# A change to a kernel

A Trainium2 kernel in Tile for eight cores. Each change is traced through the code before it is run; then its result is given, and at the end why.

## The inputs

From the reference program:

~~~python
kernel_name = 'mk_seq_preln_d1_jaxref_r8_c805de'
~~~

The reference program's inputs, by name, type and shape, before any split over the cores:

~~~text
L0_attn_x: bfloat16 [8, 512, 128]
L0_attn_ln0_g: bfloat16 [128]
L0_attn_ln0_b: bfloat16 [128]
L0_attn_ln1_g: bfloat16 [128]
L0_attn_ln1_b: bfloat16 [128]
L0_attn_time_decay: bfloat16 [128]
L0_attn_time_first: bfloat16 [128]
L0_attn_tm_k: bfloat16 [128]
L0_attn_tm_v: bfloat16 [128]
L0_attn_tm_r: bfloat16 [128]
L0_attn_Wk: bfloat16 [128, 128]
L0_attn_Wv: bfloat16 [128, 128]
L0_attn_Wr: bfloat16 [128, 128]
L0_attn_Wo: bfloat16 [128, 128]
L0_attn_cm_k: bfloat16 [128]
L0_attn_cm_r: bfloat16 [128]
L0_attn_Wck: bfloat16 [128, 512]
L0_attn_Wcv: bfloat16 [512, 128]
L0_attn_Wcr: bfloat16 [128, 128]
L0_ffn_ln1_g: bfloat16 [128]
L0_ffn_ln1_b: bfloat16 [128]
L0_ffn_ln2_g: bfloat16 [128]
L0_ffn_ln2_b: bfloat16 [128]
L0_ffn_Wq: bfloat16 [128, 128]
L0_ffn_Wk: bfloat16 [128, 128]
L0_ffn_Wv: bfloat16 [128, 128]
L0_ffn_Wo: bfloat16 [128, 128]
L0_ffn_Wg: bfloat16 [128, 8]
L0_ffn_W1: bfloat16 [8, 128, 512]
L0_ffn_b1: bfloat16 [8, 512]
L0_ffn_W2: bfloat16 [8, 512, 128]
L0_ffn_b2: bfloat16 [8, 128]
~~~

## The kernel

This version passes the check below. Lines that stand in the diff are not repeated here, as marked.

~~~python
import concourse.bass as bass
import concourse.tile as tile
from concourse import mybir
from concourse.masks import make_identity
from concourse.libnrt import PhysicalAddress, get_dma_mask_from_physical, logical_to_physical_core_id
F32 = mybir.dt.float32
BF = mybir.dt.bfloat16
HF = mybir.dt.float16
ACT = mybir.ActivationFunctionType
ALU = mybir.AluOpType
T, C, FF, E, H = 512, 128, 512, 8, 16
EPS = 1e-5
SHIFT = 40.0
def input_shard_spec():
    return {"L0_attn_x": (("core_a", "core_b", "hbm"), None, None)}
def kernel(tc, ins, outs):
    nc = tc.nc
    V, S, G, P = nc.vector, nc.scalar, nc.gpsimd, nc.tensor
    A = lambda n: ins["L0_attn_" + n]
    Fn = lambda n: ins["L0_ffn_" + n]
    out = outs[0]
    with tc.sbuf_pool(name="w", bufs=1) as wp, tc.sbuf_pool(name="a", bufs=1) as ap:
        def wt(shape, dt=BF, name=None):
            return wp.tile(shape, dt, name=name)
        def at(shape, dt=BF, name=None):
            return ap.tile(shape, dt, name=name)
        S.preload_act_table_set("natural_log_exp_and_others")
        xtok = at([128, 4, 128], BF, "xtok")
        names = [("a", "ln0_g"), ("a", "ln0_b"), ("a", "tm_k"), ("a", "tm_v"), ("a", "tm_r"),
                 ("a", "time_decay"), ("a", "time_first")]
        names2 = [("a", "ln1_g"), ("a", "ln1_b"), ("a", "cm_k"), ("a", "cm_r"),
                  ("f", "ln1_g"), ("f", "ln1_b"), ("f", "ln2_g"), ("f", "ln2_b")]
        NV, NV2 = len(names), len(names2)
# ... lines 34 to 40 stand in the diff
        make_identity(nc, ident[:])
        def load(name, src, shape, eng):
            t = wt(shape, BF, name)
            eng.dma_start(out=t[:], in_=src)
            return t
        wk = load("wk", A("Wk")[:], [128, 128], nc.scalar)
        wv = load("wv", A("Wv")[:], [128, 128], nc.sync)
        wr = load("wr", A("Wr")[:], [128, 128], nc.sync)
        wo = load("wo", A("Wo")[:], [128, 128], G)
        for i in range(NV2):
            (nc.sync if i % 2 else G).dma_start(out=vrow2[i:i + 1, :], in_=src[names2[i]][:].unsqueeze(0))
        wck = load("wck", A("Wck")[:], [128, 512], nc.sync)
        wcr = load("wcr", A("Wcr")[:], [128, 128], G)
        wcv = load("wcv", A("Wcv")[:].rearrange("(c p) d -> p c d", p=128), [128, 4, 128], nc.sync)
        fq = load("fq", Fn("Wq")[:], [128, 128], nc.sync)
        fk = load("fk", Fn("Wk")[:], [128, 128], nc.sync)
        fv = load("fv", Fn("Wv")[:], [128, 128], nc.sync)
        fo = load("fo", Fn("Wo")[:], [128, 128], nc.sync)
        fg = load("fg", Fn("Wg")[:], [128, 8], nc.sync)
        b2 = load("b2", Fn("b2")[:], [8, 128], nc.sync)
        b1r = load("b1r", Fn("b1")[:].rearrange("e (c p) -> (e c) p", p=128), [32, 128], nc.sync)
# ... lines 62 to 76 stand in the diff
        vec2 = wt([128, 8], F32, "vec2")
        hm = wt([128, 4], F32, "hm")
        b1t = wt([128, 32], F32, "b1t")
        ctxT = at([128, 512], HF, "ctxT")
# ... lines 81 to 109 stand in the diff
                V.bn_stats(out=st0[:, n, :], in_=xtok[:, n, :])
            for n in range(4):
                V.bn_aggr(out=mv0[:, n, :], in_=st0[:, n, :])
            lr0 = at([128, 2, 4], F32, "lr0")
            r0 = at([128, 2, 4], F32, "r0")
# ... lines 115 to 405 stand in the diff
                    if rank:
                        pa = PhysicalAddress.from_phys(phys[0], node_id=arm.node_id_4)
                        cc.remote_dma(every[:, rank, fs], yo[:, fs], remote_sem=cc.sems[f], pid=pa.pnc,
                                      routing_id=pa.rid,
                                      dma_engine_mask=get_dma_mask_from_physical(phys[rank], phys[0]))
                    else:
                        if f == 0:
# ... lines 413 to 418 stand in the diff
~~~

## The check

Each version is built for the chip and then run in the instruction-level simulator with its race detector on. The run must end, and the outputs must be finite and agree with the reference within bounds. A version can fail by a data race, a semaphore race, a deadlock, NaN or inf, wrong values, a read of memory that it has not written, or a refusal by the build. The simulator fills memory that was never written with NaN and refuses most reads of bytes that still belong to an earlier tile. Tile gives a tile its slot at its first write; tiles of one tag take their slots in the order in which the code first writes them, while other ready work may be reordered; a deadlock over slots is found when the kernel is built. The race detector takes semaphore waits and drains, with what follows from them, as order. Queue order serves between TensorE's matmuls and transposes, except in the row-tile case below; on another engine it does not order a compute instruction's write after an earlier compute instruction's read, whatever the distance. It also counts as data races, when nothing orders them, two engines on one PSUM bank and 32-partition quadrant, reads included; two matmuls from different row tiles of one tiling mode into one bank and quadrant; and two Pool instructions in which different Q7 cores both read or both write the same 16 partitions, the cores being counted from each operand's start partition. A wait on an engine's compute instruction covers its earlier compute instructions. Most reads of SBUF or PSUM bytes last written under another tensor's name are refused, padding included.

## Change 1, to the kernel above

~~~diff
--- before.py
+++ after.py
@@ -34,7 +34,7 @@
         vrow = wt([NV, 128], BF, "vrow")
         vrow2 = wt([NV2, 128], BF, "vrow2")
         src = {sn: (A(sn[1]) if sn[0] == "a" else Fn(sn[1])) for sn in names + names2}
-        nc.sync.dma_start(out=xtok[:], in_=A("x")[0].rearrange("(p n) c -> p n c", p=128))
+        nc.sync.dma_start(out=xtok[:].rearrange("p (f k) c -> p f k c", f=2), in_=A("x")[0].rearrange("(f p k) c -> p f k c", f=2, k=2))
         for i in range(NV):
             (nc.sync if i % 2 else nc.scalar).dma_start(out=vrow[i:i + 1, :], in_=src[names[i]][:].unsqueeze(0))
         ident = wt([128, 128], BF, "ident")
@@ -62,15 +62,15 @@
         w1 = load("w1", Fn("W1")[:].rearrange("e d f -> d e f"), [128, 8, 512], nc.sync)
         w2 = load("w2", Fn("W2")[:].rearrange("e (c p) d -> p e c d", p=128), [128, 8, 4, 128], nc.sync)
         identh = wt([128, 128], HF, "identh")
-        V.tensor_copy(out=identh[:], in_=ident[:])
         cm = wt([128, 128], BF, "cm")
         jm = wt([128, 128], BF, "jm")
         G.memset(jm[:], 1.0 / 128)
-        V.tensor_tensor(out=cm[:], in0=ident[:], in1=jm[:], op=ALU.subtract)
         eps1 = wt([128, 1], F32, "eps1")
         G.memset(eps1[:], EPS)
         eps2 = wt([128, 1], F32, "eps2")
         G.memset(eps2[:], EPS * EPS)
+        c30 = wt([128, 1], F32, "c30")
+        G.memset(c30[:], 30.0)
         every = at([128, 8, 512], BF, "every")
         G.memset(every[:], 0.0)
         vec = wt([128, 8], F32, "vec")
@@ -81,29 +81,12 @@
         xmT = at([128, 512], HF, "xmT")
         xl2 = at([128, 512], HF, "xl2")
         qT = at([128, 512], HF, "qT")
+        kf = at([128, 512], HF, "kf")
         km = at([128, 4, 512], HF, "km")
         vaug = at([128, 4, 16, 9], HF, "vaug")
         with tc.psum_pool(name="pm", bufs=8) as pm:
             def ps(shape=(128, 512), dt=F32):
                 return pm.tile(list(shape), dt, name="ps")
-            V.tensor_reduce(out=hm[:], in_=ident[:].rearrange("p (g j d) -> p j g d", g=4, j=4),
-                            axis=mybir.AxisListType.XY, op=ALU.add)
-            def stats(xc, tag):
-                sq = at([128, 512], BF, "sq" + tag)
-                S.activation(out=sq[:], in_=xc[:], func=ACT.Square)
-                var = ps()
-                P.matmul(var[:], lhsT=jm[:], rhs=sq[:], start=True, stop=True)
-                return var
-            def rstd(var, tag, scale, epst):
-                lv = at([128, 512], F32, "lv" + tag)
-                S.activation(out=lv[:], in_=var[:], func=ACT.Ln, bias=epst[:], scale=scale)
-                r = at([128, 512], F32, "rs" + tag)
-                S.activation(out=r[:], in_=lv[:], func=ACT.Exp, scale=-0.5)
-                return r
-            def affine(dst, xc, r, g, b, tag):
-                xh = at([128, 512], HF, "xh" + tag)
-                V.tensor_tensor(out=xh[:], in0=xc[:], in1=r[:], op=ALU.mult)
-                V.tensor_scalar(out=dst, in0=xh[:], scalar1=g, scalar2=b, op0=ALU.mult, op1=ALU.add)
             st0 = at([128, 4, 6], F32, "st0")
             mv0 = at([128, 4, 2], F32, "mv0")
             for n in range(4):
@@ -115,291 +98,359 @@
             S.activation(out=lr0[:, 0, :], in_=mv0[:, :, 1], func=ACT.Ln, bias=eps2[:], scale=1.0 + EPS)
             S.activation(out=lr0[:, 1, :], in_=mv0[:, :, 1], func=ACT.Ln, bias=eps1[:], scale=1.0)
             S.activation(out=r0[:], in_=lr0[:], func=ACT.Exp, scale=-0.5)
-            xbt = at([128, 4, 128], HF, "xbt")
-            xlt = at([128, 4, 128], HF, "xlt")
-            px = ps((128, 4, 128), HF)
-            for n in range(4):
-                V.tensor_scalar(out=xbt[:, n, :], in0=xtok[:, n, :], scalar1=mv0[:, n, 0:1],
-                                scalar2=r0[:, 0, n:n + 1], op0=ALU.subtract, op1=ALU.mult)
-                P.transpose(px[:, n, :], xbt[:, n, :], identh[:])
+            V.tensor_copy(out=identh[:], in_=ident[:])
             pv = ps((128, 8), BF)
             P.transpose(pv[:, :NV], vrow[:], ident[:NV, :NV])
             V.tensor_copy(out=vec[:, :NV], in_=pv[:, :NV])
             col = {sn: vec[:, i:i + 1] for i, sn in enumerate(names)}
             col.update({sn: vec2[:, i:i + 1] for i, sn in enumerate(names2)})
+            xbt = at([128, 4, 128], HF, "xbt")
+            xlt = at([128, 4, 128], HF, "xlt")
             xa = at([128, 514], HF, "xa")
             G.memset(xa[:, 0:2], 0.0)
-            V.tensor_scalar(out=xa[:, 2:514].rearrange("c (p n) -> c n p", n=4), in0=px[:],
-                            scalar1=col[("a", "ln0_g")], scalar2=col[("a", "ln0_b")], op0=ALU.mult, op1=ALU.add)
+            for f in range(2):
+                px = ps((128, 2, 128), HF)
+                for k in range(2):
+                    n = 2 * f + k
+                    V.tensor_scalar(out=xbt[:, n, :], in0=xtok[:, n, :], scalar1=mv0[:, n, 0:1],
+                                    scalar2=r0[:, 0, n:n + 1], op0=ALU.subtract, op1=ALU.mult)
+                    P.transpose(px[:, k, :], xbt[:, n, :], identh[:])
+                V.tensor_scalar(out=xa[:, 2 + 256 * f:258 + 256 * f].rearrange("c (p k) -> c k p", k=2), in0=px[:],
+                                scalar1=col[("a", "ln0_g")], scalar2=col[("a", "ln0_b")], op0=ALU.mult, op1=ALU.add)
+            def mixw(w, t, n, tag, eng):
+                wa = wt([128, n], HF, "wa" + tag)
+                wb = wt([128, n], HF, "wb" + tag)
+                eng.tensor_scalar(out=wa[:], in0=w[:], scalar1=t, scalar2=None, op0=ALU.mult)
+                eng.tensor_tensor(out=wb[:], in0=w[:], in1=wa[:], op=ALU.subtract)
+                return wa, wb
+            dw = wt([128, 1], F32, "dw")
+            S.activation(out=dw[:], in_=col[("a", "time_decay")], func=ACT.Exp)
+            V.tensor_scalar(out=dw[:], in0=dw[:], scalar1=-1.0, scalar2=None, op0=ALU.mult)
+            wka, wkb = mixw(wk, col[("a", "tm_k")], 128, "k", V)
+            wva, wvb = mixw(wv, col[("a", "tm_v")], 128, "v", G)
+            wra, wrb = mixw(wr, col[("a", "tm_r")], 128, "r", G)
+            def hv(t, f, o=0):
+                return t[:, o + 256 * f:o + 256 * f + 256]
+            def mix2(wa, wb, x, f, pt):
+                P.matmul(pt, lhsT=wa, rhs=hv(x, f, 2), start=True, stop=False)
+                P.matmul(pt, lhsT=wb, rhs=hv(x, f, 1), start=False, stop=True)
+            pp = at([128, 512], F32, "pp")
+            ar = at([128, 4, 512], HF, "ar")
+            gg = at([128, 512], F32, "gg")
+            G.memset(ar[:, 0, 0:1], 0.0)
+            G.memset(gg[:, 0:1], 0.0)
+            ku = at([128, 512], F32, "ku")
+            e1 = at([128, 512], F32, "e1")
+            e2 = at([128, 512], HF, "e2")
+            ff = at([128, 2, 512], HF, "ff")
+            vb = at([128, 512], HF, "vb")
+            sr = at([128, 512], F32, "sr")
+            srh = at([128, 512], HF, "srh")
+            ab = at([128, 2, 514], HF, "ab")
+            G.memset(ab[:, :, 0:2], 0.0)
+            ev = at([128, 512], HF, "ev")
+            fv2 = at([128, 512], HF, "fv2")
+            den = at([128, 512], HF, "den")
+            ld = at([128, 512], F32, "ld")
+            rd = at([128, 512], HF, "rd")
+            num = at([128, 512], HF, "num")
+            rwkv = at([128, 512], HF, "rwkv")
+            kp, vp, rp = [None] * 2, [None] * 2, [None] * 2
+            HH = range(2)
+            for f in HH:
+                kp[f] = ps((128, 256))
+                mix2(wka[:], wkb[:], xa, f, kp[f][:])
+                V.tensor_tensor_scan(out=hv(pp, f), data0=dw[:].broadcast_to([128, 256]), data1=kp[f][:],
+                                     initial=-1e38 if f == 0 else pp[:, 255:256], op0=ALU.add, op1=ALU.max)
+                lo = 1 if f == 0 else 256
+                hi = 256 * f + 256
+                S.activation(out=hv(ku, f), in_=kp[f][:], func=ACT.Identity, bias=col[("a", "time_first")])
+                V.scalar_tensor_tensor(out=ar[:, 0, lo:hi], in0=pp[:, lo - 1:hi - 1], scalar=dw[:], in1=pp[:, lo:hi],
+                                       op0=ALU.add, op1=ALU.subtract)
+                S.activation(out=hv(e1, f), in_=hv(ar[:, 0, :], f), func=ACT.Exp)
+                V.tensor_tensor(out=hv(ar[:, 1, :], f), in0=kp[f][:], in1=hv(pp, f), op=ALU.subtract)
+                S.activation(out=hv(e2, f), in_=hv(ar[:, 1, :], f), func=ACT.Exp)
+                G.tensor_tensor(out=gg[:, lo:hi], in0=ku[:, lo:hi], in1=pp[:, lo - 1:hi - 1], op=ALU.subtract)
+                vp[f] = ps((128, 256))
+                mix2(wva[:], wvb[:], xa, f, vp[f][:])
+                S.activation(out=hv(vb, f), in_=vp[f][:], func=ACT.Copy)
+                V.tensor_tensor_scan(out=hv(ab[:, 1, :], f, 2), data0=hv(e1, f), data1=hv(e2, f),
+                                     initial=0.0 if f == 0 else ab[:, 1, 257:258], op0=ALU.mult, op1=ALU.add)
+                V.tensor_tensor(out=hv(ev, f), in0=hv(e2, f), in1=hv(vb, f), op=ALU.mult)
+                V.tensor_tensor_scan(out=hv(ab[:, 0, :], f, 2), data0=hv(e1, f), data1=hv(ev, f),
+                                     initial=0.0 if f == 0 else ab[:, 0, 257:258], op0=ALU.mult, op1=ALU.add)
+                V.tensor_scalar(out=hv(ar[:, 2, :], f), in0=hv(gg, f), scalar1=-1.0, scalar2=0.0, op0=ALU.mult, op1=ALU.min)
+                V.tensor_scalar(out=hv(ar[:, 3, :], f), in0=hv(gg, f), scalar1=0.0, scalar2=None, op0=ALU.min)
+                fsl = slice(256 * f, hi)
+                S.activation(out=ff[:, :, fsl], in_=ar[:, 2:4, fsl], func=ACT.Exp)
+                G.tensor_tensor(out=hv(fv2, f), in0=ff[:, 1, fsl], in1=hv(vb, f), op=ALU.mult)
+                V.tensor_tensor(out=hv(den, f), in0=ff[:, 0, fsl], in1=hv(ab[:, 1, :], f, 1), op=ALU.mult)
+                V.tensor_tensor(out=hv(den, f), in0=hv(den, f), in1=ff[:, 1, fsl], op=ALU.add)
+                S.activation(out=hv(ld, f), in_=hv(den, f), func=ACT.Ln)
+                S.activation(out=hv(rd, f), in_=hv(ld, f), func=ACT.Exp, scale=-1.0)
+                rp[f] = ps((128, 256))
+                mix2(wra[:], wrb[:], xa, f, rp[f][:])
+                S.activation(out=hv(sr, f), in_=rp[f][:], func=ACT.Relu, bias=c30[:])
+                S.activation(out=hv(sr, f), in_=hv(sr, f), func=ACT.Exp, scale=-1.0, bias=c30[:])
+                S.activation(out=hv(sr, f), in_=hv(sr, f), func=ACT.Ln, bias=1.0)
+                S.activation(out=hv(srh, f), in_=hv(sr, f), func=ACT.Exp, scale=-1.0)
+                V.tensor_tensor(out=hv(num, f), in0=ff[:, 0, fsl], in1=hv(ab[:, 0, :], f, 1), op=ALU.mult)
+                V.tensor_tensor(out=hv(num, f), in0=hv(num, f), in1=hv(fv2, f), op=ALU.add)
+                V.tensor_tensor(out=hv(num, f), in0=hv(num, f), in1=hv(srh, f), op=ALU.mult)
+                V.tensor_tensor(out=hv(rwkv, f), in0=hv(num, f), in1=hv(rd, f), op=ALU.mult)
             for n in range(4):
                 G.tensor_scalar(out=xlt[:, n, :], in0=xtok[:, n, :], scalar1=mv0[:, n, 0:1],
                                 scalar2=r0[:, 1, n:n + 1], op0=ALU.subtract, op1=ALU.mult)
-            def mixw(w, t, n, tag):
-                wa = wt([128, n], HF, "wa" + tag)
-                wb = wt([128, n], HF, "wb" + tag)
-                G.tensor_scalar(out=wa[:], in0=w[:], scalar1=t, scalar2=None, op0=ALU.mult)
-                G.tensor_tensor(out=wb[:], in0=w[:], in1=wa[:], op=ALU.subtract)
-                return wa, wb
-            wka, wkb = mixw(wk, col[("a", "tm_k")], 128, "k")
-            wva, wvb = mixw(wv, col[("a", "tm_v")], 128, "v")
-            wra, wrb = mixw(wr, col[("a", "tm_r")], 128, "r")
             pv2 = ps((128, 8), BF)
             P.transpose(pv2[:], vrow2[:], ident[:NV2, :NV2])
             V.tensor_copy(out=vec2[:], in_=pv2[:])
-            wcka, wckb = mixw(wck, col[("a", "cm_k")], 512, "ck")
-            wcra, wcrb = mixw(wcr, col[("a", "cm_r")], 128, "cr")
             wom = wt([128, 1], F32, "wom")
             V.tensor_reduce(out=wom[:], in_=wo[:], axis=mybir.AxisListType.X, op=ALU.add)
             V.tensor_scalar(out=wom[:], in0=wom[:], scalar1=-1.0 / 128, scalar2=None, op0=ALU.mult)
             woc = wt([128, 128], HF, "woc")
             V.tensor_scalar(out=woc[:], in0=wo[:], scalar1=wom[:], scalar2=None, op0=ALU.add)
-            dw = wt([128, 1], F32, "dw")
-            S.activation(out=dw[:], in_=col[("a", "time_decay")], func=ACT.Exp)
-            V.tensor_scalar(out=dw[:], in0=dw[:], scalar1=-1.0, scalar2=None, op0=ALU.mult)
-            def mix2(wa, wb, x, pt):
-                P.matmul(pt, lhsT=wa, rhs=x[:, 2:514], start=True, stop=False)
-                P.matmul(pt, lhsT=wb, rhs=x[:, 1:513], start=False, stop=True)
-            kp, vp, rp = ps(), ps(), ps()
-            mix2(wka[:], wkb[:], xa, kp[:])
-            mix2(wva[:], wvb[:], xa, vp[:])
-            mix2(wra[:], wrb[:], xa, rp[:])
-            pp = at([128, 512], F32, "pp")
-            ar = at([128, 4, 512], HF, "ar")
-            gg = at([128, 512], HF, "gg")
-            G.memset(ar[:, 0, 0:1], 0.0)
-            G.memset(gg[:, 0:1], 0.0)
-            V.tensor_tensor_scan(out=pp[:], data0=dw[:].broadcast_to([128, 512]), data1=kp[:],
-                                 initial=-1e38, op0=ALU.add, op1=ALU.max)
-            V.scalar_tensor_tensor(out=ar[:, 0, 1:512], in0=pp[:, 0:511], scalar=dw[:], in1=pp[:, 1:512],
-                                   op0=ALU.add, op1=ALU.subtract)
-            V.tensor_tensor(out=ar[:, 1, :], in0=kp[:], in1=pp[:], op=ALU.subtract)
-            e1 = at([128, 512], F32, "e1")
-            e2 = at([128, 512], HF, "e2")
-            S.activation(out=e1[:], in_=ar[:, 0, :], func=ACT.Exp)
-            S.activation(out=e2[:], in_=ar[:, 1, :], func=ACT.Exp)
-            V.scalar_tensor_tensor(out=gg[:, 1:512], in0=kp[:, 1:512], scalar=col[("a", "time_first")],
-                                   in1=pp[:, 0:511], op0=ALU.add, op1=ALU.subtract)
-            V.tensor_scalar(out=ar[:, 2, :], in0=gg[:], scalar1=-1.0, scalar2=0.0, op0=ALU.mult, op1=ALU.min)
-            V.tensor_scalar(out=ar[:, 3, :], in0=gg[:], scalar1=0.0, scalar2=None, op0=ALU.min)
-            ff = at([128, 2, 512], HF, "ff")
-            S.activation(out=ff[:], in_=ar[:, 2:4, :], func=ACT.Exp)
-            vb = at([128, 512], HF, "vb")
-            S.activation(out=vb[:], in_=vp[:], func=ACT.Copy)
-            er = at([128, 512], F32, "er")
-            S.activation(out=er[:], in_=rp[:], func=ACT.Exp, scale=-1.0)
-            sr = at([128, 512], F32, "sr")
-            V.tensor_scalar(out=sr[:], in0=er[:], scalar1=1e13, scalar2=1.0, op0=ALU.min, op1=ALU.add)
-            ab = at([128, 2, 514], HF, "ab")
-            G.memset(ab[:, :, 0:2], 0.0)
-            V.tensor_tensor_scan(out=ab[:, 1, 2:514], data0=e1[:], data1=e2[:], initial=0.0, op0=ALU.mult, op1=ALU.add)
-            ev = at([128, 512], HF, "ev")
-            V.tensor_tensor(out=ev[:], in0=e2[:], in1=vb[:], op=ALU.mult)
-            V.tensor_tensor_scan(out=ab[:, 0, 2:514], data0=e1[:], data1=ev[:], initial=0.0, op0=ALU.mult, op1=ALU.add)
-            den = at([128, 512], HF, "den")
-            V.tensor_tensor(out=den[:], in0=ff[:, 0, :], in1=ab[:, 1, 1:513], op=ALU.mult)
-            V.tensor_tensor(out=den[:], in0=den[:], in1=ff[:, 1, :], op=ALU.add)
-            dsr = at([128, 512], F32, "dsr")
-            V.tensor_tensor(out=dsr[:], in0=den[:], in1=sr[:], op=ALU.mult)
-            ld = at([128, 512], F32, "ld")
-            S.activation(out=ld[:], in_=dsr[:], func=ACT.Ln)
-            rd = at([128, 512], F32, "rd")
-            S.activation(out=rd[:], in_=ld[:], func=ACT.Exp, scale=-1.0)
-            num = at([128, 512], HF, "num")
-            fv2 = at([128, 512], HF, "fv2")
-            V.tensor_tensor(out=fv2[:], in0=ff[:, 1, :], in1=vb[:], op=ALU.mult)
-            V.tensor_tensor(out=num[:], in0=ff[:, 0, :], in1=ab[:, 0, 1:513], op=ALU.mult)
-            V.tensor_tensor(out=num[:], in0=num[:], in1=fv2[:], op=ALU.add)
-            rwkv = at([128, 512], HF, "rwkv")
-            V.tensor_tensor(out=rwkv[:], in0=num[:], in1=rd[:], op=ALU.mult)
-            x1c = ps()
-            P.matmul(x1c[:], lhsT=woc[:], rhs=rwkv[:], start=True, stop=False)
-            xx1 = ps()
-            P.matmul(xx1[:], lhsT=wo[:], rhs=rwkv[:], start=True, stop=False)
-            for n in range(4):
-                tv = lambda t: t[:].rearrange("c (p n) -> c n p", n=4)[:, n, :]
-                P.matmul(tv(x1c), lhsT=xlt[:, n, :], rhs=identh[:], start=False, stop=(n == 3))
-            for n in range(4):
-                P.matmul(tv(xx1), lhsT=xlt[:, n, :], rhs=identh[:], start=False, stop=False)
-                P.matmul(tv(xx1), lhsT=xtok[:, n, :], rhs=ident[:], start=False, stop=(n == 3))
-            xx1s = at([128, 512], F32, "xx1s")
-            S.activation(out=xx1s[:], in_=xx1[:], func=ACT.Copy)
-            var1 = stats(x1c, "1")
-            r1 = rstd(var1, "1", 1.0, eps1)
+            wcra, wcrb = mixw(wcr, col[("a", "cm_r")], 128, "cr", G)
+            wcka, wckb = mixw(wck, col[("a", "cm_k")], 512, "ck", G)
+            V.tensor_reduce(out=hm[:], in_=ident[:].rearrange("p (g j d) -> p j g d", g=4, j=4),
+                            axis=mybir.AxisListType.XY, op=ALU.add)
+            V.tensor_tensor(out=cm[:], in0=ident[:], in1=jm[:], op=ALU.subtract)
+            sq = at([128, 512], BF, "sq")
+            lv = at([128, 512], F32, "lv")
+            rs = at([128, 2, 512], F32, "rs")
+            xh = at([128, 512], HF, "xh")
             xcm = at([128, 514], HF, "xcm")
             G.memset(xcm[:, 0:2], 0.0)
-            affine(xcm[:, 2:514], x1c, r1, col[("a", "ln1_g")], col[("a", "ln1_b")], "1")
-            rrp = ps()
-            mix2(wcra[:], wcrb[:], xcm, rrp[:])
-            er2 = at([128, 512], F32, "er2")
-            S.activation(out=er2[:], in_=rrp[:], func=ACT.Exp, scale=-1.0)
-            V.tensor_scalar(out=er2[:], in0=er2[:], scalar1=1e13, scalar2=1.0, op0=ALU.min, op1=ALU.add)
-            S.activation(out=er2[:], in_=er2[:], func=ACT.Ln)
+            s2 = at([128, 512], F32, "s2")
             sg = at([128, 512], HF, "sg")
-            S.activation(out=sg[:], in_=er2[:], func=ACT.Exp, scale=-1.0)
-            kv = ps()
             kk = at([128, 4, 512], HF, "kk")
-            for c in range(4):
-                kc = ps()
-                mix2(wcka[:, c * 128:(c + 1) * 128], wckb[:, c * 128:(c + 1) * 128], xcm, kc[:])
-                if c % 2 == 0:
-                    S.activation(out=kk[:, c, :], in_=kc[:], func=ACT.Relu)
-                    V.tensor_tensor(out=kk[:, c, :], in0=kk[:, c, :], in1=kk[:, c, :], op=ALU.mult)
-                else:
-                    V.tensor_scalar(out=kk[:, c, :], in0=kc[:], scalar1=0.0, scalar2=None, op0=ALU.max)
-                    S.activation(out=kk[:, c, :], in_=kk[:, c, :], func=ACT.Square)
-                P.matmul(kv[:], lhsT=wcv[:, c, :], rhs=kk[:, c, :], start=(c == 0), stop=(c == 3))
             rk = at([128, 512], F32, "rk")
-            V.tensor_tensor(out=rk[:], in0=kv[:], in1=sg[:], op=ALU.mult)
-            V.tensor_tensor(out=xmT[:], in0=rk[:], in1=xx1s[:], op=ALU.add)
-            xc2 = ps()
-            P.matmul(xc2[:], lhsT=cm[:], rhs=xmT[:], start=True, stop=True)
-            var2 = stats(xc2, "2")
-            rB2 = rstd(var2, "2b", 1.0 + EPS, eps2)
-            rA2 = rstd(var2, "2a", 1.0, eps1)
             hT = at([128, 512], HF, "hT")
-            affine(hT[:], xc2, rB2, col[("f", "ln1_g")], col[("f", "ln1_b")], "2")
-            V.tensor_tensor(out=xl2[:], in0=xc2[:], in1=rA2[:], op=ALU.mult)
-            qp, kp2, vp2 = ps(), ps(), ps((128, 4, 128))
-            P.matmul(qp[:], lhsT=fq[:], rhs=hT[:], start=True, stop=True)
-            P.matmul(kp2[:], lhsT=fk[:], rhs=hT[:], start=True, stop=True)
-            S.activation(out=qT[:], in_=qp[:], func=ACT.Copy)
-            for j in range(4):
-                if j % 2 == 0:
-                    V.tensor_scalar(out=km[:, j, :], in0=kp2[:], scalar1=hm[:, j:j + 1], scalar2=None, op0=ALU.mult)
-                else:
-                    S.activation(out=km[:, j, :], in_=kp2[:], func=ACT.Copy, scale=hm[:, j:j + 1])
-            for n in range(4):
-                P.matmul(vp2[:, n, :], lhsT=hT[:, n * 128:(n + 1) * 128], rhs=fv[:], start=True, stop=True)
             G.memset(vaug[:], 1.0)
-            for n in range(4):
-                V.tensor_copy(out=vaug[:, n, :, 0:8], in_=vp2[:, n, :].rearrange("p (h d) -> p h d", d=8))
+            def var_of(xc, f):
+                S.activation(out=hv(sq, f), in_=xc, func=ACT.Square)
+                var = ps((128, 256))
+                P.matmul(var[:], lhsT=jm[:], rhs=hv(sq, f), start=True, stop=True)
+                return var
+            def rstd(var, f, i, scale, epst):
+                S.activation(out=hv(lv, f), in_=var[:], func=ACT.Ln, bias=epst[:], scale=scale)
+                S.activation(out=hv(rs[:, i, :], f), in_=hv(lv, f), func=ACT.Exp, scale=-0.5)
+            for f in HH:
+                tv = lambda t, k: t[:].rearrange("c (p k) -> c k p", k=2)[:, k, :]
+                x1c = ps((128, 256))
+                P.matmul(x1c[:], lhsT=woc[:], rhs=hv(rwkv, f), start=True, stop=False)
+                xx1 = ps((128, 256))
+                for k in range(2):
+                    P.matmul(tv(x1c, k), lhsT=xlt[:, 2 * f + k, :], rhs=identh[:], start=False, stop=(k == 1))
+                P.matmul(xx1[:], lhsT=wo[:], rhs=hv(rwkv, f), start=True, stop=False)
+                for k in range(2):
+                    P.matmul(tv(xx1, k), lhsT=xlt[:, 2 * f + k, :], rhs=identh[:], start=False, stop=False)
+                    P.matmul(tv(xx1, k), lhsT=xtok[:, 2 * f + k, :], rhs=ident[:], start=False, stop=(k == 1))
+                var1 = var_of(x1c[:], f)
+                rstd(var1, f, 0, 1.0, eps1)
+                V.tensor_tensor(out=hv(xh, f), in0=x1c[:], in1=hv(rs[:, 0, :], f), op=ALU.mult)
+                V.tensor_scalar(out=hv(xcm, f, 2), in0=hv(xh, f), scalar1=col[("a", "ln1_g")],
+                                scalar2=col[("a", "ln1_b")], op0=ALU.mult, op1=ALU.add)
+                kv = ps((128, 256))
+                for c in range(4):
+                    kc = ps((128, 256))
+                    mix2(wcka[:, c * 128:(c + 1) * 128], wckb[:, c * 128:(c + 1) * 128], xcm, f, kc[:])
+                    S.activation(out=hv(kk[:, c, :], f), in_=kc[:], func=ACT.Relu)
+                    V.tensor_tensor(out=hv(kk[:, c, :], f), in0=hv(kk[:, c, :], f), in1=hv(kk[:, c, :], f), op=ALU.mult)
+                    P.matmul(kv[:], lhsT=wcv[:, c, :], rhs=hv(kk[:, c, :], f), start=(c == 0), stop=(c == 3))
+                rrp = ps((128, 256))
+                mix2(wcra[:], wcrb[:], xcm, f, rrp[:])
+                S.activation(out=hv(s2, f), in_=rrp[:], func=ACT.Relu, bias=c30[:])
+                S.activation(out=hv(s2, f), in_=hv(s2, f), func=ACT.Exp, scale=-1.0, bias=c30[:])
+                S.activation(out=hv(s2, f), in_=hv(s2, f), func=ACT.Ln, bias=1.0)
+                S.activation(out=hv(sg, f), in_=hv(s2, f), func=ACT.Exp, scale=-1.0)
+                V.tensor_tensor(out=hv(rk, f), in0=kv[:], in1=hv(sg, f), op=ALU.mult)
+                V.tensor_tensor(out=hv(xmT, f), in0=hv(rk, f), in1=xx1[:], op=ALU.add)
+                xc2 = ps((128, 256))
+                P.matmul(xc2[:], lhsT=cm[:], rhs=hv(xmT, f), start=True, stop=True)
+                var2 = var_of(xc2[:], f)
+                rstd(var2, f, 0, 1.0 + EPS, eps2)
+                V.tensor_tensor(out=hv(xh, f), in0=xc2[:], in1=hv(rs[:, 0, :], f), op=ALU.mult)
+                V.tensor_scalar(out=hv(hT, f), in0=hv(xh, f), scalar1=col[("f", "ln1_g")],
+                                scalar2=col[("f", "ln1_b")], op0=ALU.mult, op1=ALU.add)
+                kp2, qp, vp2 = ps((128, 256)), ps((128, 256)), ps((128, 2, 128))
+                P.matmul(kp2[:], lhsT=fk[:], rhs=hv(hT, f), start=True, stop=True)
+                P.matmul(qp[:], lhsT=fq[:], rhs=hv(hT, f), start=True, stop=True)
+                S.activation(out=hv(kf, f), in_=kp2[:], func=ACT.Copy)
+                V.tensor_copy(out=hv(qT, f), in_=qp[:])
+                for j in range(4):
+                    V.tensor_scalar(out=hv(km[:, j, :], f), in0=hv(kf, f), scalar1=hm[:, j:j + 1], scalar2=None,
+                                    op0=ALU.mult)
+                for k in range(2):
+                    n = 2 * f + k
+                    P.matmul(vp2[:, k, :], lhsT=hT[:, n * 128:(n + 1) * 128], rhs=fv[:], start=True, stop=True)
+                V.tensor_copy(out=vaug[:, 2 * f:2 * f + 2, :, 0:8], in_=vp2[:].rearrange("p n (h d) -> p n h d", d=8))
+                rstd(var2, f, 1, 1.0, eps1)
+                V.tensor_tensor(out=hv(xl2, f), in0=xc2[:], in1=hv(rs[:, 1, :], f), op=ALU.mult)
         zz = wt([1, 512], BF, "zz")
         G.memset(zz[:], 0.0)
-        with tc.psum_pool(name="pc", bufs=1) as pc, tc.psum_pool(name="psc", bufs=3) as psc, \
-                tc.sbuf_pool(name="et", bufs=4) as ep:
-            ctx = [pc.tile([128, 2, 16, 9], F32, name="ctx%d" % i, padded_shape=[128, 512]) if False else
-                   pc.tile([128, 2, 16, 9], F32, name="ctx%d" % i) for i in range(2)]
-            for i in range(2):
-                P.matmul(ctx[i][:].rearrange("p a h d -> p (a h d)"), lhsT=zz[:, 0:128], rhs=zz[:, 0:288],
-                         start=True, stop=False, skip_group_check=True)
-            for j in range(4):
-                for gp in range(2):
-                    for kt in range(4):
-                        sp = psc.tile([128, 2, 512], F32, name="sp")
-                        for gi in range(2):
-                            g = gp * 2 + gi
-                            P.matmul(sp[:, gi, :], lhsT=km[32 * g:32 * g + 32, j, kt * 128:(kt + 1) * 128],
-                                     rhs=qT[32 * g:32 * g + 32, :], start=True, stop=True,
-                                     tile_position=(32 * g, 0))
-                        et = ep.tile([128, 2, 512], BF, name="et")
-                        S.activation(out=et[:], in_=sp[:], func=ACT.Exp, scale=8.0 ** -0.5, bias=-SHIFT)
-                        for gi in range(2):
-                            h = 4 * (gp * 2 + gi) + j
-                            for qt in range(4):
-                                P.matmul(ctx[qt // 2][:, qt % 2, h, :], lhsT=et[:, gi, qt * 128:(qt + 1) * 128],
-                                         rhs=vaug[:, kt, h, :], start=False, stop=(kt == 3),
-                                         skip_group_check=True)
-            rz = at([128, 4, 16], F32, "rz")
-            ctok = at([128, 4, 128], HF, "ctok")
-            for i in range(2):
-                V.reciprocal(out=rz[:, 2 * i:2 * i + 2, :], in_=ctx[i][:, :, :, 8])
-                V.tensor_tensor(out=ctok[:, 2 * i:2 * i + 2, :].rearrange("p a (h d) -> p (a h) d", d=8),
-                                in0=ctx[i][:, :, :, 0:8].rearrange("p a h d -> p (a h) d"),
-                                in1=rz[:, 2 * i:2 * i + 2, :].rearrange("p a h -> p (a h)").unsqueeze(2).broadcast_to([128, 32, 8]),
+        ones = wt([128, 1], BF, "ones")
+        G.memset(ones[:], 1.0)
+        def tk(t, f, k):
+            return t[:, 256 * f:256 * f + 256].rearrange("c (p k) -> c k p", k=2)[:, k, :]
+        rz = at([128, 4, 16], F32, "rz")
+        ctok = at([128, 4, 128], HF, "ctok")
+        st2 = at([128, 4, 6], F32, "st2")
+        mv2 = at([128, 4, 2], F32, "mv2")
+        r2 = at([128, 4, 1], F32, "r2")
+        xh2 = at([128, 4, 128], HF, "xh2")
+        mT = at([128, 512], HF, "mT")
+        top = at([128, 4, 8], F32, "top")
+        ts = at([128, 4], F32, "ts")
+        lgs = at([128, 4, 8], F32, "lgs")
+        dl = at([128, 4, 8], F32, "dl")
+        mk = at([128, 4, 8], F32, "mk")
+        gate = at([128, 4, 8], F32, "gate")
+        gateb = at([128, 4, 8], HF, "gateb")
+        gT = at([8, 4, 128], HF, "gT")
+        acc = at([128, 4, 128], F32, "acc")
+        yo = at([128, 512], BF, "yo")
+        ok = at([128, 2, 32], F32, "ok")
+        okc = at([128, 2], F32, "okc")
+        okb = at([128, 2], BF, "okb")
+        flag = at([1, 1], mybir.dt.int32, "flag")
+        with tc.psum_pool(name="psc", bufs=2) as psc, tc.psum_pool(name="pcx", bufs=2) as pcx, \
+                tc.psum_pool(name="pps", bufs=4) as pps, tc.sbuf_pool(name="et", bufs=4) as ep, \
+                tc.sbuf_pool(name="hh", bufs=8) as hp:
+            def sc2():
+                return psc.tile([128, 2, 512], F32, name="sc")
+            def ph(shape, dt=F32):
+                return pps.tile(list(shape), dt, name="ph")
+            ctx = []
+            for f in range(2):
+                c = pcx.tile([128, 512], F32, name="ctx")
+                P.matmul(c[:, 0:288], lhsT=zz[:, 0:128], rhs=zz[:, 0:288], start=True, stop=False, skip_group_check=True)
+                ctx.append(c[:, 0:288].rearrange("p (a h d) -> p a h d", a=2, h=16))
+            def att(f, j, kt):
+                sp = sc2()
+                spv = sp[:].rearrange("p a (b q) -> p (a b) q", b=2)
+                for g in range(4):
+                    P.matmul(spv[:, g, :], lhsT=km[32 * g:32 * g + 32, j, kt * 128:(kt + 1) * 128],
+                             rhs=qT[32 * g:32 * g + 32, 256 * f:256 * f + 256], start=True, stop=True,
+                             tile_position=(32 * g, 0))
+                et = ep.tile([128, 4, 256], BF, name="et")
+                S.activation(out=et[:], in_=spv, func=ACT.Exp, scale=8.0 ** -0.5, bias=-SHIFT)
+                for g in range(4):
+                    ev_ = et[:, g, :].rearrange("p (q k) -> p k q", k=2)
+                    for k in range(2):
+                        P.matmul(ctx[f][:, k, 4 * g + j, :], lhsT=ev_[:, k, :], rhs=vaug[:, kt, 4 * g + j, :],
+                                 start=False, stop=(kt == 3), skip_group_check=True)
+            def post_a(f, cx):
+                ns = slice(2 * f, 2 * f + 2)
+                V.reciprocal(out=rz[:, ns, :], in_=cx[:, :, :, 8])
+                V.tensor_tensor(out=ctok[:, ns, :].rearrange("p a (h d) -> p (a h) d", d=8),
+                                in0=cx[:, :, :, 0:8].rearrange("p a h d -> p (a h) d"),
+                                in1=rz[:, ns, :].rearrange("p a h -> p (a h)").unsqueeze(2).broadcast_to([128, 32, 8]),
                                 op=ALU.mult)
-        with tc.psum_pool(name="pn", bufs=4) as pn, tc.psum_pool(name="py", bufs=3) as py, \
-                tc.sbuf_pool(name="hh", bufs=8) as hp:
-            def ps2(shape=(128, 512), dt=F32):
-                return pn.tile(list(shape), dt, name="ps2")
-            pb = ps2((128, 32), BF)
+                pct = ph((128, 256), HF)
+                for k in range(2):
+                    P.transpose(pct[:, k * 128:(k + 1) * 128], ctok[:, 2 * f + k, :], identh[:])
+                V.tensor_copy(out=ctxT[:, 256 * f:256 * f + 256], in_=pct[:])
+                x2 = ph((128, 2, 128))
+                for k in range(2):
+                    P.matmul(x2[:, k, :], lhsT=tk(xl2, f, k), rhs=identh[:], start=True, stop=False)
+                    P.matmul(x2[:, k, :], lhsT=ctxT[:, 256 * f + 128 * k:256 * f + 128 * k + 128], rhs=fo[:],
+                             start=False, stop=True)
+                    V.bn_stats(out=st2[:, 2 * f + k, :], in_=x2[:, k, :])
+                for k in range(2):
+                    V.bn_aggr(out=mv2[:, 2 * f + k, :], in_=st2[:, 2 * f + k, :])
+                G.tensor_scalar(out=r2[:, ns, :], in0=mv2[:, ns, 1:2], scalar1=EPS, scalar2=-0.5, op0=ALU.add, op1=ALU.pow)
+                pm2 = ph((128, 2, 128), HF)
+                for k in range(2):
+                    n = 2 * f + k
+                    V.tensor_scalar(out=xh2[:, n, :], in0=x2[:, k, :], scalar1=mv2[:, n, 0:1], scalar2=r2[:, n, :],
+                                    op0=ALU.subtract, op1=ALU.mult)
+                    P.transpose(pm2[:, k, :], xh2[:, n, :], identh[:])
+                V.tensor_scalar(out=mT[:, 256 * f:256 * f + 256], in0=pm2[:].rearrange("c k p -> c (k p)"),
+                                scalar1=col[("f", "ln2_g")], scalar2=col[("f", "ln2_b")], op0=ALU.mult, op1=ALU.add)
+                lg = ph((128, 2, 8))
+                for k in range(2):
+                    n = 2 * f + k
+                    P.matmul(lg[:, k, :], lhsT=mT[:, n * 128:n * 128 + 128], rhs=fg[:], start=True, stop=True)
+                V.tensor_copy(out=lgs[:, ns, :], in_=lg[:])
+                for k in range(2):
+                    V.max(out=top[:, 2 * f + k, :], in_=lgs[:, 2 * f + k, :])
+                V.tensor_tensor(out=ts[:, ns], in0=top[:, ns, 0], in1=top[:, ns, 1], op=ALU.add)
+                V.scalar_tensor_tensor(out=dl[:, ns, :], in0=lgs[:, ns, :], scalar=-2.0,
+                                       in1=ts[:, ns].unsqueeze(2).broadcast_to([128, 2, 8]), op0=ALU.mult, op1=ALU.add)
+                V.tensor_tensor(out=mk[:, ns, :], in0=lgs[:, ns, :],
+                                in1=top[:, ns, 1].unsqueeze(2).broadcast_to([128, 2, 8]), op=ALU.is_ge)
+                return x2
+            def post_b(f, x2, tanh):
+                ns = slice(2 * f, 2 * f + 2)
+                if tanh:
+                    S.activation(out=dl[:, ns, :], in_=dl[:, ns, :], func=ACT.Tanh, scale=-0.5)
+                    V.tensor_scalar(out=dl[:, ns, :], in0=dl[:, ns, :], scalar1=0.5, scalar2=0.5, op0=ALU.mult, op1=ALU.add)
+                else:
+                    V.tensor_scalar(out=dl[:, ns, :], in0=dl[:, ns, :], scalar1=30.0, scalar2=None, op0=ALU.min)
+                    S.activation(out=dl[:, ns, :], in_=dl[:, ns, :], func=ACT.Exp)
+                    V.tensor_scalar(out=dl[:, ns, :], in0=dl[:, ns, :], scalar1=1.0, scalar2=None, op0=ALU.add)
+                    V.reciprocal(out=dl[:, ns, :], in_=dl[:, ns, :])
+                V.tensor_tensor(out=gate[:, ns, :], in0=dl[:, ns, :], in1=mk[:, ns, :], op=ALU.mult)
+                V.tensor_copy(out=gateb[:, ns, :], in_=gate[:, ns, :])
+                pg = ph((8, 2, 128), HF)
+                for k in range(2):
+                    P.transpose(pg[:, k, :], gateb[:, 2 * f + k, :], identh[:])
+                V.tensor_copy(out=gT[:, ns, :], in_=pg[:])
+                pr = ph((128, 2, 128))
+                for k in range(2):
+                    P.matmul(pr[:, k, :], lhsT=tk(xl2, f, k), rhs=identh[:], start=True, stop=False)
+                    P.matmul(pr[:, k, :], lhsT=ctxT[:, 256 * f + 128 * k:256 * f + 128 * k + 128], rhs=fo[:],
+                             start=False, stop=False)
+                    P.matmul(pr[:, k, :], lhsT=tk(xmT, f, k), rhs=identh[:], start=False, stop=False)
+                    P.matmul(pr[:, k, :], lhsT=gT[:, 2 * f + k, :], rhs=b2[:], start=False, stop=True)
+                V.tensor_copy(out=acc[:, ns, :], in_=pr[:])
+            def expert(e, fs, last):
+                w = 256 * len(fs)
+                lo = 256 * fs[0]
+                hts = []
+                for c in range(4):
+                    if c % 2 == 0:
+                        h1 = sc2()
+                    P.matmul(h1[:, c % 2, 0:w], lhsT=w1[:, e, c * 128:(c + 1) * 128], rhs=mT[:, lo:lo + w], start=True, stop=True)
+                    ht = hp.tile([128, 512], BF, name="ht")
+                    S.activation(out=ht[:, 0:w], in_=h1[:, c % 2, 0:w], func=ACT.Gelu_apprx_tanh,
+                                 bias=b1t[:, e * 4 + c:e * 4 + c + 1])
+                    hts.append(ht)
+                yp = pcx.tile([128, 512], F32, name="ctx")[:].rearrange("p (n c) -> p n c", n=4)
+                for n in range(2 * len(fs)):
+                    for c in range(4):
+                        P.matmul(yp[:, n, :], lhsT=hts[c][:, n * 128:n * 128 + 128], rhs=w2[:, e, c, :],
+                                 start=(c == 0), stop=(c == 3))
+                for n in range(2 * len(fs)):
+                    m = 2 * fs[0] + n
+                    V.scalar_tensor_tensor(out=(yo[:, m * 128:(m + 1) * 128] if m // 2 in last else acc[:, m, :]),
+                                           in0=yp[:, n, :], scalar=gate[:, m, e:e + 1],
+                                           in1=acc[:, m, :], op0=ALU.mult, op1=ALU.add)
+            pb = ph((128, 32), BF)
             P.transpose(pb[:], b1r[:], ident[:32, :32])
             V.tensor_copy(out=b1t[:], in_=pb[:])
-            pct = ps2((128, 512), HF)
-            for n in range(4):
-                P.transpose(pct[:, n * 128:(n + 1) * 128], ctok[:, n, :], identh[:])
-            V.tensor_copy(out=ctxT[:], in_=pct[:])
-            fom = wt([128, 1], F32, "fom")
-            V.tensor_reduce(out=fom[:], in_=fo[:], axis=mybir.AxisListType.X, op=ALU.add)
-            V.tensor_scalar(out=fom[:], in0=fom[:], scalar1=-1.0 / 128, scalar2=None, op0=ALU.mult)
-            foc = wt([128, 128], HF, "foc")
-            V.tensor_scalar(out=foc[:], in0=fo[:], scalar1=fom[:], scalar2=None, op0=ALU.add)
-            x2c = ps2()
-            P.matmul(x2c[:], lhsT=ident[:], rhs=xl2[:], start=True, stop=False)
-            P.matmul(x2c[:], lhsT=foc[:], rhs=ctxT[:], start=False, stop=True)
-            sq = at([128, 512], BF, "sq3")
-            S.activation(out=sq[:], in_=x2c[:], func=ACT.Square)
-            var = ps2()
-            P.matmul(var[:], lhsT=jm[:], rhs=sq[:], start=True, stop=True)
-            lv = at([128, 512], F32, "lv3")
-            S.activation(out=lv[:], in_=var[:], func=ACT.Ln, bias=eps1[:])
-            r3 = at([128, 512], F32, "rs3")
-            S.activation(out=r3[:], in_=lv[:], func=ACT.Exp, scale=-0.5)
-            xh3 = at([128, 512], HF, "xh3")
-            V.tensor_tensor(out=xh3[:], in0=x2c[:], in1=r3[:], op=ALU.mult)
-            mT = at([128, 512], HF, "mT")
-            V.tensor_scalar(out=mT[:], in0=xh3[:], scalar1=col[("f", "ln2_g")], scalar2=col[("f", "ln2_b")],
-                            op0=ALU.mult, op1=ALU.add)
-            def tk(t, n):
-                f, k = divmod(n, 2)
-                return t[:, 256 * f:256 * f + 256].rearrange("c (p k) -> c k p", k=2)[:, k, :]
-            lg = ps2((128, 4, 8))
-            for n in range(4):
-                P.matmul(lg[:, n, :], lhsT=tk(mT, n), rhs=fg[:], start=True, stop=True)
-            lgs = at([128, 4, 8], F32, "lgs")
-            V.tensor_copy(out=lgs[:], in_=lg[:])
-            top = at([128, 4, 8], F32, "top")
-            for n in range(4):
-                V.max(out=top[:, n, :], in_=lgs[:, n, :])
-            ts = at([128, 4], F32, "ts")
-            V.tensor_tensor(out=ts[:], in0=top[:, :, 0], in1=top[:, :, 1], op=ALU.add)
-            dl = at([128, 4, 8], F32, "dl")
-            V.scalar_tensor_tensor(out=dl[:], in0=lgs[:], scalar=-2.0, in1=ts[:].unsqueeze(2).broadcast_to([128, 4, 8]),
-                                   op0=ALU.mult, op1=ALU.add)
-            mk = at([128, 4, 8], F32, "mk")
-            V.tensor_tensor(out=mk[:], in0=lgs[:], in1=top[:, :, 1].unsqueeze(2).broadcast_to([128, 4, 8]), op=ALU.is_ge)
-            V.tensor_scalar(out=dl[:], in0=dl[:], scalar1=30.0, scalar2=None, op0=ALU.min)
-            S.activation(out=dl[:], in_=dl[:], func=ACT.Exp)
-            V.tensor_scalar(out=dl[:], in0=dl[:], scalar1=1.0, scalar2=None, op0=ALU.add)
-            V.reciprocal(out=dl[:], in_=dl[:])
-            gate = at([128, 4, 8], F32, "gate")
-            V.tensor_tensor(out=gate[:], in0=dl[:], in1=mk[:], op=ALU.mult)
-            gateb = at([128, 4, 8], HF, "gateb")
-            V.tensor_copy(out=gateb[:], in_=gate[:])
-            gT = at([8, 4, 128], HF, "gT")
-            pg = ps2((8, 4, 128), HF)
-            for n in range(4):
-                P.transpose(pg[:, n, :], gateb[:, n, :], identh[:])
-            V.tensor_copy(out=gT[:], in_=pg[:])
-            pr = py.tile([128, 4, 128], F32, name="py")
-            for n in range(4):
-                P.matmul(pr[:, n, :], lhsT=tk(xmT, n), rhs=ident[:], start=True, stop=False)
-                P.matmul(pr[:, n, :], lhsT=tk(xl2, n), rhs=ident[:], start=False, stop=False)
-                P.matmul(pr[:, n, :], lhsT=tk(ctxT, n), rhs=fo[:], start=False, stop=False)
-                P.matmul(pr[:, n, :], lhsT=gT[:, n, :], rhs=b2[:], start=False, stop=True)
-            acc = at([128, 4, 128], F32, "acc")
-            V.tensor_copy(out=acc[:], in_=pr[:])
-            yo = at([128, 512], BF, "yo")
-            for e in range(8):
-                hts = []
-                for c in range(4):
-                    h1 = ps2()
-                    P.matmul(h1[:], lhsT=w1[:, e, c * 128:(c + 1) * 128], rhs=mT[:], start=True, stop=True)
-                    ht = hp.tile([128, 512], BF, name="ht")
-                    S.activation(out=ht[:], in_=h1[:], func=ACT.Gelu_apprx_tanh, bias=b1t[:, e * 4 + c:e * 4 + c + 1])
-                    hts.append(ht)
-                yp = py.tile([128, 4, 128], F32, name="py")
-                for n in range(4):
-                    for c in range(4):
-                        P.matmul(yp[:, n, :], lhsT=tk(hts[c], n), rhs=w2[:, e, c, :],
-                                 start=(c == 0), stop=(c == 3))
-                for n in range(4):
-                    V.scalar_tensor_tensor(out=(acc[:, n, :] if e < 7 else yo[:, n * 128:(n + 1) * 128]),
-                                           in0=yp[:, n, :], scalar=gate[:, n, e:e + 1],
-                                           in1=acc[:, n, :], op0=ALU.mult, op1=ALU.add)
+            steps = [(j, kt) for j in range(4) for kt in range(4)]
+            with tc.manual_schedule(engines={mybir.EngineType.Activation}):
+                for j, kt in steps:
+                    att(0, j, kt)
+                x20 = post_a(0, ctx[0])
+                for i, (j, kt) in enumerate(steps):
+                    if i == 9:
+                        post_b(0, x20, False)
+                    att(1, j, kt)
+                x21 = post_a(1, ctx[1])
+                expert(0, [0], [])
+                expert(1, [0], [])
+                post_b(1, x21, True)
+                for e in range(2, 8):
+                    expert(e, [0, 1], [0] if e == 7 else [])
+                expert(0, [1], [])
+                expert(1, [1], [1])
         with tc.collective(replica_groups=[list(range(8))], shared_outs=[every[:]], sems=2) as cc:
             for f in range(2):
                 fs = slice(256 * f, 256 * f + 256)
-                for arm in tc.SwitchCoreId([mybir.EngineType.Pool]):
+                ov = out[:].rearrange("r (f p k) c -> f p r (k c)", f=2, k=2)[f]
+                for arm in tc.SwitchCoreId([mybir.EngineType.Pool, mybir.EngineType.SP]):
                     rank = arm.logical % 8
                     base = arm.logical - rank
                     phys = [logical_to_physical_core_id(base + r, arm.node_id_4) for r in range(8)]
@@ -413,6 +464,5 @@
                             cc.wait_entry_barrier(synchronizes=[every[:]])
                         n = sum(bin(get_dma_mask_from_physical(p, phys[0])).count("1") for p in phys[1:])
                         cc.wait_inc(cc.sems[f], n, acquire=[every[:, :, fs]])
-                ov = out[:].rearrange("r (f p k) c -> f p r (k c)", f=2, k=2)[f]
-                nc.scalar.dma_start(out=ov[:, 0, :], in_=yo[:, fs])
-                nc.sync.dma_start(out=ov[:, 1:8, :], in_=every[:, 1:8, fs])
+                        nc.sync.dma_start(out=ov[:, 0, :], in_=yo[:, fs])
+                        nc.sync.dma_start(out=ov[:, 1:8, :], in_=every[:, 1:8, fs])
~~~

### Trace

1. The hunks, in order.
 - The `xtok` load becomes `"(f p k) c -> p f k c"`: partition p, slot n=2f+k holds token 256f+2p+k.
 - The `identh` copy, `cm` and `hm` move later. `c30` [128,1] is added.
 - `kf` [128,512] is added, and the helpers `stats` and `affine` go.
 - The front part is split into halves f=0,1, with 256-column PSUM tiles of tag "ps" (`pm`, bufs=8).
 - New sigmoid chains run Relu, Exp, Ln, Exp. `gg` becomes F32 and is written by Pool.
 - Attention is now per query half: tag "sc" [128,2,512] (`psc`, bufs=2), "ctx" [128,512] (`pcx`, bufs=2), "ph" (`pps`, bufs=4). Four row tiles write each `sp`.
 - `post_a` and `post_b` work per half, and `expert` takes one half or both, with a manual order on Activation.
 - In the collective, `SwitchCoreId` gains SP, and the output DMAs move into rank 0's branch.

2. Token layout. `xa[:, 2+256f:258+256f]` viewed `"c (p k) -> c k p"` receives `px[:, k, p]`, so token 256f+2p+k lands at column 2+256f+2p+k. For f=0, p=0, k=1 that is column 3, token 1. For f=1, p=127, k=1 it is column 513, token 511. `hv(x, f, 1)` for f=1 reads columns 257..512, the previous token. Column 257 was written by the f=0 pass. The layout is consistent.

3. Scans across halves. Is the carry right? For f=1 `initial=pp[:, 255:256]` is the last column of half 0. `ab[:, 1, 257:258]` is token 255 at offset 2, also right. The shifted read `hv(ab[:, 1, :], f, 1)` for f=1 starts at column 257. `ar[:, 0, lo:hi]` has lo=1, hi=256 at first and lo=256, hi=512 next, and column 0 comes from the memset. `gg` follows the same bounds. Its Pool operands `ku` and `pp` are both SBUF, so Pool touches no PSUM. Every byte has a writer.

4. Sigmoid. With x = `rp`, Relu(x+30)=u, and Exp(-u+30) is exp(-x) for x above -30 and exp(30) below. Ln(1+that), then Exp of its negative, gives sigmoid(x). `c30` is written by `G.memset(c30[:], 30.0)`. The values stay finite and the chain closes.

5. The `pm` pool. The largest "ps" tile is now [128,256] F32 = 1,024 B, padded to a bank, so 8 slots take 8 banks. In the second loop `x1c`, `xx1`, `var`, `kv`, a `kc`, `rrp`, `xc2` and `var2` are allocated over time. `x1c` ends at `xh`, and `xx1` ends at `xmT`. For `kv`, `kc`, `rrp`, `xc2`, `var2`, `kp2`, `qp`, `vp2`, each reused slot's earlier readers come earlier in the code. `xc2` and `var2` survive to `xl2`, and between their first writes and that read only `kp2`, `qp` and `vp2` are added. No slot cycle shows. The scope closes before the next PSUM pools open.

6. PSUM space of the attention scope. Three pools open in one `with` and live together: `psc` bufs=2, `pcx` bufs=2, `pps` bufs=4.
 - "sc": [128,2,512] F32 = 4,096 B = 2 banks. 2 slots make 4 banks.
 - "ctx": [128,512] F32 = 2,048 B = 1 bank. 2 slots make 2 banks.
 - "ph": the largest tiles, `x2` and `pr`, are 2·128·4 = 1,024 B. 4 slots.

 The open question is whether a 1,024 B slot is padded. PSUM tiles are padded to one bank, and two live tiles never share one. So "ph" takes 4 banks, and the sum is 4+2+4 = 10 banks, 20,480 B. The Trainium skill's PSUM page gives 8 banks of 2 KiB, 16,384 B per partition. The excess is 4,096 B.

 The earlier pools compare as follows: `pc` had two tiles of 1,152 B (one bank each) and `psc` 3·2, making 8; `pn` 4 and `py` 3 made 7. Both fit with bank padding. Unpadded "ph" slots would give 8,192+4,096+4,096 = 16,384 B, exactly full, so the finding depends on the padding rule as stated.

7. Score matmuls. `spv = sp[:].rearrange("p a (b q) -> p (a b) q", b=2)`, and g runs 0..3. g=0 writes `sp[:,0,0:256]`, g=1 `sp[:,0,256:512]`, g=2 `sp[:,1,0:256]`, g=3 `sp[:,1,256:512]`. So g=0 and g=1 share the first bank over all 128 output partitions. Their tile positions are (0,0) and (32,0), which are different row tiles of one tiling mode. Before, `sp[:, gi, :]` gave each its own bank. Could queue order close this? It does not across row tiles, and the PSUM page of the Trainium skill says such a pair raises the collision error. Nothing waits between g=0 and g=1. If the build were to succeed, this would be a data race in every `att` call.

8. Attention values. `et[:, g, :]` viewed `"p (q k) -> p k q"` gives ctx partition q, slot k = token 256f+2q+k. Keys `km[..., kt*128:]` and `vaug[:, kt]` are both in time order, since `vp2` uses `hT[:, n*128:...]`. `zz` opens the bank with start=True over columns 0:288, and later matmuls add. Head 4g+j matches `hm`'s grouping.

9. Post and experts. `ctxT` and `mT` are in (f,k,p) order, while `xl2` and `xmT` are in time order read through `tk`, so they agree. Half 0 gets experts 0, 1, then 2..7, with `yo` written at e=7. Half 1 gets 2..7, then 0, then 1 with last=[1]. Each expert is applied once per half. `acc[:, 2:4]` is written in `post_b(1, ...)` before e=2. For `expert(0,[0])` `yp` takes a "ctx" slot after `ctx[0]`'s readers, which are in `post_a(0)`.

10. `r2` uses Pool with `op1=ALU.pow` on SBUF data; the Trainium skill does not say whether Pool has it. The Relu, Exp, Ln and Tanh operands are ordinary. The output DMAs sit after `wait_inc` in rank 0's branch, and SP is in the switch list. Lines 413 to 418 are partly left out, and nothing printed shows a fault there.

11. Weighing. Two faults stand. The pools of step 6 ask for 10 banks of 8, a refusal while the kernel is built and before anything runs. The row tiles of step 7 would be a race on every schedule, but only if a build exists. The first ranks ahead; should 1,024 B slots go unpadded, the second takes its place. The forecast is a build refusal for lack of PSUM space.

Verdict before the run: the build refuses it (chance of passing: 4 in 100).

### Result

The version was refused by the build.

~~~text
AssertionError: tensor_scalar on nc.gpsimd: op0=add and op1=pow must each be one of bypass, add, subtract, mult, max, min, is_equal, is_gt, is_ge, is_le, is_lt, the Pool engine's TENSOR_SCALAR op set (neuron-cc: NCC_IXCG966 "Instruction engine check failed (Pool)"; a bit-vector op pair is a Vector-engine-only form there, NCC_IBIR766). not_equal and the bit-vector ops run on nc.vector.tensor_scalar; divide, pow, mod and abs_max on neither engine's tensor_scalar
~~~

## Trying a fix

Step 10 left open whether Pool has `pow`; the message answers it for `tensor_scalar`. In `post_a`, the change's `G.tensor_scalar(out=r2[:, ns, :], ..., op0=ALU.add, op1=ALU.pow)` pairs an allowed `add` with a `pow` that neither engine's tensor_scalar has, so moving it to Vector would not help. The repair must supply (variance + EPS) to the power -0.5; Ln with bias `eps1`, then Exp with scale -0.5, do so as for `lr0` and `r0`. No other printed Pool operation leaves the set. The build stopped before showing the faults of steps 6 and 7, so they are mended too: `pps` gets 2 slots, for 4 + 2 + 2 = 8 banks, and each bank of `sp` holds two key tiles of one row tile instead of two row tiles.

~~~diff
--- before.py
+++ after.py
@@ -315,5 +315,5 @@
         flag = at([1, 1], mybir.dt.int32, "flag")
         with tc.psum_pool(name="psc", bufs=2) as psc, tc.psum_pool(name="pcx", bufs=2) as pcx, \
-                tc.psum_pool(name="pps", bufs=4) as pps, tc.sbuf_pool(name="et", bufs=4) as ep, \
+                tc.psum_pool(name="pps", bufs=2) as pps, tc.sbuf_pool(name="et", bufs=4) as ep, \
                 tc.sbuf_pool(name="hh", bufs=8) as hp:
             def sc2():
@@ -329,15 +329,17 @@
                 sp = sc2()
                 spv = sp[:].rearrange("p a (b q) -> p (a b) q", b=2)
-                for g in range(4):
-                    P.matmul(spv[:, g, :], lhsT=km[32 * g:32 * g + 32, j, kt * 128:(kt + 1) * 128],
+                for b in range(4):
+                    g, kb = 2 * (kt // 2) + b // 2, 2 * (kt % 2) + b % 2
+                    P.matmul(spv[:, b, :], lhsT=km[32 * g:32 * g + 32, j, kb * 128:(kb + 1) * 128],
                              rhs=qT[32 * g:32 * g + 32, 256 * f:256 * f + 256], start=True, stop=True,
                              tile_position=(32 * g, 0))
                 et = ep.tile([128, 4, 256], BF, name="et")
                 S.activation(out=et[:], in_=spv, func=ACT.Exp, scale=8.0 ** -0.5, bias=-SHIFT)
-                for g in range(4):
-                    ev_ = et[:, g, :].rearrange("p (q k) -> p k q", k=2)
+                for b in range(4):
+                    g, kb = 2 * (kt // 2) + b // 2, 2 * (kt % 2) + b % 2
+                    ev_ = et[:, b, :].rearrange("p (q k) -> p k q", k=2)
                     for k in range(2):
-                        P.matmul(ctx[f][:, k, 4 * g + j, :], lhsT=ev_[:, k, :], rhs=vaug[:, kt, 4 * g + j, :],
-                                 start=False, stop=(kt == 3), skip_group_check=True)
+                        P.matmul(ctx[f][:, k, 4 * g + j, :], lhsT=ev_[:, k, :], rhs=vaug[:, kb, 4 * g + j, :],
+                                 start=False, stop=(kb == 3), skip_group_check=True)
             def post_a(f, cx):
                 ns = slice(2 * f, 2 * f + 2)
@@ -359,5 +361,6 @@
                 for k in range(2):
                     V.bn_aggr(out=mv2[:, 2 * f + k, :], in_=st2[:, 2 * f + k, :])
-                G.tensor_scalar(out=r2[:, ns, :], in0=mv2[:, ns, 1:2], scalar1=EPS, scalar2=-0.5, op0=ALU.add, op1=ALU.pow)
+                S.activation(out=r2[:, ns, :], in_=mv2[:, ns, 1:2], func=ACT.Ln, bias=eps1[:], scale=1.0)
+                S.activation(out=r2[:, ns, :], in_=r2[:, ns, :], func=ACT.Exp, scale=-0.5)
                 pm2 = ph((128, 2, 128), HF)
                 for k in range(2):
~~~

Ln and Exp are already built for `r0`, so the refusal should go. Each head still meets key tiles 0 to 3 once. Two `ph` slots suffice: only `x2` and `pm2` must live together, and every later tile follows a reader of an earlier one. The two new activations join the manual order before the second half's scores, which should close no cycle. Later lines were never built, and the collective's arms rest on left-out lines, so some risk remains. Chance of passing: 66 in 100.

The patched version passed the check.

The run confirms the patch, which cures the refusal for the check and was not run on a chip. No run tested the `pps` or row-tile hunks alone, so neither is proven necessary. It gives up two of four `ph` slots and moves the power from Pool to Activation, where it joins the manual order. The forecast places the two new activations before the second half's scores; that holds for `post_a(0, ctx[0])` alone, since `post_a(1, ctx[1])` issues its pair after them. The forecast's "the collective's arms rest on left-out lines" is false: the kernel and diff together print them all.

## Why change 1 failed

The deciding rule is in the message: both operations of a Pool `tensor_scalar` must belong to its stated set. One allowed operation does not make the pair legal, and the instruction is refused while the kernel is built. Before the change, this normalisation took Ln and Exp on the Scalar engine (`lv3`, `rs3`), so no Pool operation set applied to it.

On a chip. The build refuses this version, so no program exists and nothing reaches a chip.

The trace in hindsight. The refusal was forecast, but by a wrong cause: step 11 ranked PSUM space first. Step 10 held the real line, yet left its legality open. Step 11's "Two faults stand" is false, because it leaves out the `pow` form, and so is its ranking. Step 6's sum recounts as 2·2+2·1+4·1 = 10 banks of 8, but no refusal for PSUM space was shown. Step 7's pair, g=0 and g=1 in `sp[:,0,...]`, was not run either; the patched version changes both places, so its pass neither confirms nor refutes them. Step 10's "Lines 413 to 418 are partly left out" is false: the last hunk of change 1 prints all six.

To carry over. When a change moves arithmetic to Pool's `tensor_scalar`, check both `op0` and `op1` against that instruction's op set, and keep an unresolved legality question ranked among the possible build refusals.
